# A change to a kernel

A Trainium2 kernel in raw Bass. Each change is traced through the code before it is run; then its result is given, and at the end why.

## The inputs

From the reference program:

~~~python
kernel_name = 'mk_recurrent_d1_jaxref_r4_9cc255'
~~~

The reference program's inputs, by name, type and shape:

~~~text
L0_attn_u: float32 [8, 1024, 256]
L0_attn_D: float32 [256]
L0_attn_Lambda_re: float32 [64]
L0_attn_Lambda_im: float32 [64]
L0_attn_log_dt: float32 [256]
L0_attn_W_re: float32 [256, 64]
L0_attn_W_im: float32 [256, 64]
L0_ffn_w_gate: float32 [704, 256]
L0_ffn_w_up: float32 [704, 256]
L0_ffn_w_down: float32 [256, 704]
~~~

## The kernel

This version passes the check below. Parts that the changes do not touch are left out, as marked.

~~~python
from contextlib import ExitStack
import numpy as np
import concourse.bass as bass
from concourse import mybir
F32 = mybir.dt.float32
F16 = mybir.dt.float16
BF16 = mybir.dt.bfloat16
U32 = mybir.dt.uint32
I32 = mybir.dt.int32
ALU = mybir.AluOpType
ACT = mybir.ActivationFunctionType
AX_X = mybir.AxisListType.X
AX_XY = mybir.AxisListType.XY
P = 128
SEQS, LSEQ, H = 8, 1024, 256
NT = SEQS * LSEQ // P
NP = NT // 2
BPS = LSEQ // P
TAPS = 128
NS = 64
I = 704
BLK = 16
NB = I // BLK
XB = H // BLK
KT = H // P
NC = 2 * (NB + XB)
RT = (I + P - 1) // P
NC11 = 2 * I // P
JO, JI = 8, 2
FH, FA = 4, 8
C2 = 2
NQ = H // C2
G8 = 8
EPS = 1e-5
TINY = 1e-12
SHRINK = 1.0 + 2.0 ** -22
XS = 2.0 ** 11
CS = 2.0 ** 8
MAGIC = 1.5 * 2.0 ** 23
SQ = 0.15625 * 2.0 ** 22
C0 = 1.375 * 2.0 ** 22
EXPONENT = 0x7F800000
EXP1 = 2.0 ** 23
PARTS = ((0, NQ // 2), (NQ // 2, NQ // 4 * 3), (NQ // 4 * 3, NQ))
class Steps:
    def __init__(self, eng, sem):
        self.eng, self.sem, self.n = eng, sem, 0
    def mark(self, ins):
        ins.then_inc(self.sem, 1)
        self.n = self.n + 1
        return ins
    def settle(self, upto=None):
        self.eng.wait_ge(self.sem, self.n if upto is None else upto)
def after(eng, sem, value):
    if not isinstance(value, int) or value > 0:
        eng.wait_ge(sem, value)
def build(nc, u, u_rev, D, Lre, Lim, logdt, Wre, Wim, wg, wu, wd, out):
    kpad = nc.dram_tensor("kpad", (H, 2, 3 * P), F16)
# ... lines 59 to 61 left out
    with ExitStack() as ctx:
        ctx.enter_context(nc.allow_non_contiguous_dma(reason="a small load of D"))
        def sb(name, shape, dt):
            return ctx.enter_context(nc.sbuf_tensor(name, shape, dt))
        def sem(name):
            return ctx.enter_context(nc.semaphore(name))
# ... lines 68 to 72 left out
        id16 = sb("id16", [P, P], F16)
# ... lines 74 to 79 left out
        def carve(words):
            used[0] += words
            assert used[0] <= 14336
            return work[:, used[0] - words:used[0]]
        hilo = [carve(2 * I).bitcast(F16).rearrange("p (t c) -> p t c", t=2) for _ in range(2)]
        sg = carve(I)
        hT = [carve(I).bitcast(F16).rearrange("p (c t) -> p c t", c=NC11) for _ in range(2)]
        tpl_words = [carve(4 * 2 * P) for _ in range(2)]
        tpl = [words.bitcast(F16).rearrange("p (r c) -> p r c", c=2 * P) for words in tpl_words]
        LATE = used[0]
# ... lines 90 to 93 left out
        xhl = [xhl_words[:, 2 * H * i:2 * H * (i + 1)].bitcast(F16).rearrange("p (t c) -> p t c", t=2) for i in range(2)]
        xT_words = carve(4 * H)
        xT = [xT_words[:, 2 * H * i:2 * H * (i + 1)].bitcast(F16).rearrange("p (t c k) -> p t c k", t=2, c=4) for i in range(2)]
# ... lines 97 to 101 left out
        def small(words):
            su[0] += words
            assert su[0] <= 864
            return sm[:, su[0] - words:su[0]]
        HB, XH = slice(0, 2 * NB), slice(2 * NB, NC)
# ... lines 107 to 113 left out
        ps = ctx.enter_context(nc.psum_tensor("ps", [P, 4096], F32))
        p_gu = ps[:, 0:2 * I]
        p_hT = ps[:, 1536:1536 + I].bitcast(F16).rearrange("p (c t) -> p c t", c=NC11)
        p_hT2 = ps[:, 0:I].bitcast(F16).rearrange("p (c t) -> p c t", c=NC11)
        p_dn2 = ps[:, 3072:3072 + H]
        p_dn = ps[:, 2560:3072].rearrange("p (t h) -> p t h", t=2)
        p_cv = ps[:, 3072:3584].rearrange("p (c t) -> p c t", c=G8)
        rs_p, fl_p = (ps[:, 3584 + NC * i:3584 + NC * i + NC] for i in range(2))
        p_xT = ps[:, 1536:2048].bitcast(F16).rearrange("p (t c k) -> p t c k", t=2, c=4)
        yv = xh[:, :, :, :, :].rearrange("p q a t c -> p (q a t c)").bitcast(F32).rearrange(
            "p (q t c) -> p q t c", q=NQ, t=NT)
        def by_two(tiles):
            return tiles.rearrange("p t (q c) -> p t q c", c=C2)
        def x_part(part, g):
            return xh[:, :, part, bass.ds(g * 4, 4), :].rearrange("p q t c -> p t q c")
# ... lines 129 to 150 left out
        k_pad = sem("k_pad")
        k_zero = sem("k_zero")
        k_split = sem("k_split")
        k_dram = sem("k_dram")
        w_blk = sem("w_blk")
        k_max = sem("k_max")
        k_all = sem("k_all")
# ... lines 158 to 171 left out
        w_ca = sem("w_ca")
# ... lines 173 to 183 left out
        x_n = sem("x_n")
        x_r = sem("x_r")
        x_hl = sem("x_hl")
        x_tp = sem("x_tp")
        x_tc = sem("x_tc")
        t_in = [sem(f"t_in{i}") for i in range(2)]
        cv_h = sem("cv_h")
        cv_e = sem("cv_e")
        gu_p = sem("gu_p")
# ... lines 193 to 200 left out
        hl_v = sem("hl_v")
        hT_p = sem("hT_p")
        hT_a = sem("hT_a")
        dn_p = sem("dn_p")
# ... lines 205 to 213 left out
        RW = RT * H
        WW = 2 * RW + 2 * I
        scr, late = [0], [LATE - 1024]
        def scratch(words):
            scr[0] += words
            assert scr[0] <= LATE - 1024
            return work[:, scr[0] - words:scr[0]]
        def lasting(words):
            late[0] += words
            assert late[0] <= LATE
            return work[:, late[0] - words:late[0]]
# ... lines 225 to 259 left out
        W_MATS = ((0, nbk), (nbk, 2 * nbk), (2 * nbk, WW // BLK))
        W_COLS = (slice(0, RW), slice(RW, 2 * RW), slice(2 * RW, WW))
# ... lines 262 to 268 left out
        def by_block(words, b0, b1):
            sc = wrs[:, b0:b1].rearrange("p (b k) -> p b k", k=1).to_broadcast([P, b1 - b0, BLK])
            return words.rearrange("p (b k) -> p b k", k=BLK), sc
        def part_of(cols, out, part, width, scale):
            q = r_f16[:, cols, :].rearrange("p (t b) k -> p t (b k)", b=width // BLK)
            o = out[:, :, part * width:(part + 1) * width]
            sc = scale[:, cols, :].rearrange("p c (o i) -> p c o i", o=1)
            return q, o, sc.to_broadcast([P, cols.stop - cols.start, JO, JI])
        def columns(x, ch):
            return slice(0 if ch else 2 * NB, NC if x else 2 * NB)
        def pieces(x, ch):
            c = columns(x, ch)
            if not ch:
                return [c]
            middle = NC // 2 if x else NB
            return [slice(0, middle), slice(middle, c.stop)]
        def pieces_before(it):
            return 2 * it + 1 if not isinstance(it, int) or it > 0 else it + 2
        C_GATE, C_FLOOR, C_DOWN, C_CONV, C_ROUND = range(5)
# ... lines 288 to 292 left out
        DOWN_BANK = [512 * b for b in (4, 5, 6, 4, 5)]
# ... lines 294 to 299 left out
        NF = NT // 4
        S_CONV = NP // 4
        PAIRS = (H // G8) // 3
        S_TAIL = S_CONV + 2 * PAIRS
        def groups_before(it):
            return min((it - S_CONV) // 2 * 3 + (it - S_CONV) % 2 * 2, H // G8) if it > S_CONV else 0
        def groups_of(it):
            return groups_before(it + 1) - groups_before(it)
        PEEL = 4
        FIRST = NT // 4 - 2
        OPEN = [min(it for it in range(NP) if groups_before(it + 1) >= q1 * C2 // G8) for q0, q1 in PARTS]
        @block.sync
        def _(sp):
            def load_x(p, par):
                after(sp, x_r, p - 1)
                sp.dma_start(xin[1 - par], u_t[:, bass.ds(p * 2, 2), :]).then_inc(x_in[par], 16)
            sp.dma_start(dt, bass.AP(logdt.tensor, logdt.offset, [[0, P], [1, H]])).then_inc(s_small, 16)
            for m, w in enumerate((Lre, Lim)):
                dst = (lre, lim)[m]
                for half in range(2):
                    sp.dma_start(dst[64 * half:64 * half + 64, :], w.rearrange("(n o) -> n o", o=1)).then_inc(s_small, 16)
            for m, w in enumerate((Wre, Wim)):
                for half in range(2):
                    sp.dma_start(wn[:, m, :, 64 * half:64 * half + 64],
                                 w.rearrange("(t p) n -> p t n", p=P)).then_inc(s_wn, 16)
            sp.wait_ge(s_const, 2)
            sp.dma_start(dk[0:P:FA, :], D.rearrange("(o g) -> o g", g=16)).then_inc(s_d, 16)
            for m, w in enumerate((wg, wu)):
                base = wraw[:, m * RW:(m + 1) * RW].rearrange("p (t k) -> p t k", k=H)
                sp.dma_start(base[:, 0:RT - 1, :], w[0:(RT - 1) * P, :].rearrange("(t p) k -> p t k", p=P)).then_inc(s_w, 16)
                sp.dma_start(base[0:I - (RT - 1) * P, RT - 1, :], w[(RT - 1) * P:I, :]).then_inc(s_w, 16)
            sp.dma_start(wraw[:, 2 * RW:].rearrange("p (t i) -> p t i", t=2),
                         wd.rearrange("(t p) i -> p t i", p=P)).then_inc(s_w, 16)
            for i in range(4):
                sp.dma_start(gbuf[:, 16 * i:16 * i + 16, :], urev[:, 16 * i:16 * i + 16, :]).then_inc(s_xa[i], 16)
            for p in range(2):
                load_x(p, p)
            sp.wait_ge(k_zero, 1)
            for lo in (0, 2 * P - 1):
                w = P - 1 if lo == 0 else P
                sp.dma_start(kpad.ap()[:, :, lo:lo + w].rearrange("(p a) b i -> p (a b) i", p=P),
                             zero.bitcast(F16).rearrange("p (r i) -> p r i", i=P)[:, :, 0:w]).then_inc(k_pad, 16)
            load_x(2, 0)
            sp.dma_start(u_last, u_t[:, NT - 2:NT, :]).then_inc(u_in, 16)
            def store_filter():
                sp.wait_ge(k_split, 2)
                for part, src in enumerate((kh, kl)):
                    for a in range(8):
                        sp.dma_start(
                            bass.AP(kpad, part * 3 * P + P - 1 + 16 * a, [[16 * 6 * P, 16], [6 * P, 16], [1, 16]]),
                            src[a:P:FA, :].rearrange("p (g b) -> p g b", b=16)).then_inc(k_dram, 16)
            def load_t(n, par):
                after(sp, cv_h, n - 1)
                sp.dma_start(tpl[par], bass.AP(kpad, n * (4 * 6 * P), [[1, P], [3 * P, 8], [1, 2 * P]])
                             ).then_inc(t_in[par], 16)
            def copy_input(i):
                rows = LSEQ if i < SEQS - 1 else LSEQ - 2 * P
                sp.dma_start(out[i:i + 1, 0:rows], u[i:i + 1, 0:rows]).then_inc(o_in, 16)
            for it in range(PEEL):
                load_x(it + 3, (it + 1) % 2)
                if it == 2:
                    store_filter()
                copy_input(it)
            for it in range(PEEL, S_CONV):
                load_x(it + 3, (it + 1) % 2)
                copy_input(it)
            sp.wait_ge(k_pad, 32)
            sp.wait_ge(k_dram, 16 * 16)
            sp.wait_ge(w_ca, 13)
            load_t(0, 0)
            sp.wait_ge(x_hl, 2 * S_CONV + 4)
            load_t(1, 1)
            with sp.Fori(0, PAIRS - 1) as q:
                for par in range(2):
                    load_x(q * 2 + (S_CONV + par + 3), 1 - par)
                    for k in range(4 - 2 * par):
                        load_t(q * 6 + (4 * par + k + 2), k % 2)
            for it in range(S_TAIL - 2, NP - 3):
                load_x(it + 3, (it + 1) % 2)
                for n in range(2 * groups_before(it) + 2, min(2 * groups_before(it + 1) + 2, H // 4)):
                    load_t(n, n % 2)
            for n in range(2 * groups_before(NP - 3) + 2, H // 4):
                load_t(n, n % 2)
            for n in range(2):
                sp.wait_ge(f_t, n + 1)
                sp.dma_start(out_t[:, NT - 2 + n:NT - 1 + n, :], gbuf[:, NT - 2 + n:NT - 1 + n, :]).then_inc(f_st, 16)
            sp.wait_ge(f_st, 32)
        @block.gpsimd
        def _(pool):
# ... lines 389 to 401 left out
            def tables(it, x, ch):
                cols = columns(x, ch)
                pool.wait_ge(b6_v, it + 1)
                after(pool, hl_v, it - 1)
                pool.wait_ge(x_hl, it * 2 + 4 if x else 2 * NP)
                if ch:
                    after(pool, p2_v, it - 1)
# ... lines 409 to 427 left out
            def a_low(g):
                pool.wait_ge(a_hi, g + 1)
                nc.gpsimd.tensor_tensor(x_part(1, g), by_two(gbuf[:, 4 * g:4 * g + 4, :]), x_part(0, g), ALU.subtract
                                        ).then_inc(a_lp, 1)
            def gated(n, part):
                q0, q1 = PARTS[part]
                pool.wait_ge(g_a, n * 4 + 4)
                pool.wait_ge(cv_e, q1 * C2 // G8)
                gc = by_two(gbuf[:, 4 * n:4 * n + 4, :])[:, :, q0:q1, :]
                yc = yv[:, q0:q1, 4 * n:4 * n + 4, :].rearrange("p q t c -> p t q c")
                nc.gpsimd.tensor_tensor(gc, gc, yc, ALU.mult).then_inc(f_p, 1)
            def add_out(t0, t1):
                nc.gpsimd.dma_start(out_t[:, t0:t1, :], gbuf[:, t0:t1, :], accum_op=ALU.add).then_inc(f_out, 16)
# ... lines 441 to 470 left out
            for it in range(NP):
                tables(it, it < NP - 2, it >= 1)
                if it < NP - 2:
                    pool.wait_ge(x_hl, 2 * (it + 3))
                else:
                    pool.wait_ge(hl_v, it)
                if it < S_CONV:
                    a_low(it * 2)
# ... lines 479 to 488 left out
        def _(act):
            def a_scale(g):
                for t in range(4):
                    tile = gbuf[:, bass.ds(g * 4 + t, 1), :].rearrange("p o h -> p (o h)")
                    ins = nc.scalar.activation(tile, tile, ACT.Identity, scale=rs_c[:, bass.ds(g * 4 + t, 1)],
                                               bias=nm_c[:, bass.ds(g * 4 + t, 1)])
                ins.then_inc(a_xs, 1)
            def a_high(g, count):
                act.wait_ge(a_xs, count)
                if isinstance(g, int) and g == 0:
                    act.wait_ge(k_max, 1)
                    act.wait_ge(w_ca, 13)
                nc.scalar.activation(x_part(0, g), by_two(gbuf[:, bass.ds(g * 4, 4), :]), ACT.Copy).then_inc(a_hi, 1)
            def x_norm(p, par):
                act.wait_ge(x_in[par], (p - par) * 8 + 16)
                for t in range(2):
                    tile = xin[1 - par][:, t, :]
                    ins = nc.scalar.activation(tile, tile, ACT.Identity, scale=rstd[:, bass.ds(p * 2 + t, 1)],
                                               bias=nmr[:, bass.ds(p * 2 + t, 1)])
                ins.then_inc(x_n, 1)
            def x_copy(p, par):
                act.wait_ge(x_tp, p + 1)
                after(act, gu_p, p * 2 - 2)
                nc.scalar.copy(xT[par], p_xT).then_inc(x_tc, 1)
            def h_copy(n, par, src=p_hT):
                act.wait_ge(hT_p, n + 1)
                after(act, dn_p, n - 1)
                nc.scalar.copy(hT[par], src).then_inc(hT_a, 1)
            def silu_gate(m):
                act.wait_ge(gu_p, m + 1)
                after(act, h_v, m)
                nc.scalar.activation(sg, p_gu[:, 0:I], ACT.Silu, scale=con[:, C_GATE:C_GATE + 1]).then_inc(sg_a, 1)
            def silu_out(n, t, par, src=None):
                act.wait_ge(dn_p, n + 1)
                nc.scalar.activation(gbuf[:, bass.ds(n, 1), :].rearrange("p o h -> p (o h)"),
                                     p_dn[:, t, :] if src is None else src, ACT.Silu,
                                     scale=gsc[par][:, t:t + 1]).then_inc(g_a, 1)
            def square(it, pp, x, ch, n):
                if n == 0:
                    after(act, hl_v, it - 1)
                    after(act, x_hl, it * 2 + 4 if x else 2 * NP)
                c = pieces(x, ch)[n]
                act.wait_ge(v_v, pieces_before(it) + (n + 1))
                nc.scalar.activation(d_bf[:, c], by_blk[pp][:, c], ACT.Square,
                                     scale=float(SQ ** 0.5)).then_inc(sq_a, 1)
            def down_scale(p, par):
                act.wait_ge(p2_v, p + 1)
                after(act, g_a, p * 2 - 2)
                nc.scalar.activation(gsc[par], p2, ACT.Copy, scale=con[:, C_DOWN:C_DOWN + 1]).then_inc(gs_a, 1)
            def y_copy(c8):
                act.wait_ge(cv_h, c8 * 2 + 2)
                nc.scalar.activation(yv[:, bass.ds(c8 * 4, 4), :, :].rearrange("p q t c -> p q c t"),
                                     p_cv.rearrange("p (q c) t -> p q c t", c=C2), ACT.Copy,
                                     scale=con[:, C_CONV:C_CONV + 1]).then_inc(cv_e, 1)
            def step(it, par, x, xt, xn, gu, ch, td, a2=False, cv=0, c0=None, td1=True, first=True):
                if td:
                    h_copy(it * 2 - 4, 0)
                if a2 and first:
                    a_scale(it * 2)
                if gu and first:
                    silu_gate(it * 2)
                square(it, 1 - par, x, ch, 0)
                if ch:
                    square(it, 1 - par, x, ch, 1)
                if td and td1:
                    if a2:
                        after(act, a_lp, it)
                    silu_out(it * 2 - 5, 1, 1 - par)
                if xt:
                    x_copy(it + 1, 1 - par)
                if cv:
                    y_copy(c0)
                if xn:
                    x_norm(it + 3, 1 - par)
                if gu:
                    silu_gate(it * 2 + 1)
                if td:
                    h_copy(it * 2 - 3, 1)
                if a2:
                    if not first:
                        a_scale(it * 2)
                    scaled = it + 7 if isinstance(it, int) and it < 2 else it + (NT // 8 + 1)
                    a_high(it * 2, scaled)
                    a_high(it * 2 + 1, scaled)
                if td:
                    if a2:
                        act.wait_ge(a_lp, it)
                    silu_out(it * 2 - 4, 0, par)
                if ch:
                    down_scale(it - 1, 1 - par)
                if cv == 2:
                    y_copy(c0 + 1)
# ... lines 581 to 587 left out
            for i in range(4):
                act.wait_ge(*((k_row, i + 1) if i < 3 else (k_row4, 1)))
                nc.scalar.activation(kk[:, 8 * i:8 * i + 8, :], uu[:, 8 * i:8 * i + 8, :], ACT.Identity,
                                     bias=phi[:, 3:4]).then_inc(k_turn, 1)
# ... lines 592 to 610 left out
            def weights_out(ns):
                for n in ns:
                    act.wait_ge(w_tr, n + 1)
                    src, dst = w_out[n]
                    nc.scalar.copy(dst, src).then_inc(w_ca, 1)
            def high(m):
                act.wait_ge(w_g, m + 1)
                nc.scalar.copy(gu_hi[m], wraw[:, W_COLS[m]]).then_inc(w_h, 1)
            high(0)
            act.wait_ge(k_pad, 32)
            x_norm(1, 1)
            high(1)
            weights_out(range(0, 6))
            square(-2, 1, True, False, 0)
            weights_out(range(6, 8))
            x_copy(0, 0)
            act.wait_ge(w_g, 3)
            for k in range(2):
                nc.scalar.copy(dn_hi[k], dn_src).then_inc(w_h, 1)
            square(-1, 0, True, False, 0)
            weights_out(range(8, 11))
            x_norm(2, 0)
            act.wait_ge(w_lo, 3)
            silu_gate(0)
            weights_out(range(11, 13))
            x_copy(1, 1)
            for it in range(PEEL):
                step(it, it % 2, True, it >= 1, True, True, it >= 1, it >= 2, a2=True, td1=it >= 3, first=it >= 1)
                if it == 1:
                    for n in range(6, 8):
                        a_scale(2 * n + 1)
            with act.Fori(0, (S_CONV - PEEL) // 2) as q:
                for par in range(2):
                    step(q * 2 + (PEEL + par), par, True, True, True, True, True, True, a2=True)
            act.wait_ge(con_ok, 1)
            with act.Fori(0, PAIRS) as q:
                for par in range(2):
                    step(q * 2 + (S_CONV + par), par, True, True, True, True, True, True, cv=2 - par, c0=q * 3 + 2 * par)
            for it in range(S_TAIL, NP - 2):
                step(it, it % 2, True, True, it < NP - 3, True, True, True, cv=groups_of(it), c0=groups_before(it))
            step(NP - 2, 0, False, True, False, True, True, True)
            step(NP - 1, 1, False, False, False, True, True, True)
            step(NP, 0, False, False, False, False, True, True)
            silu_out(NT - 3, 1, 0)
            for t in range(2):
                h_copy(NT - 2 + t, t, (p_hT, p_hT2)[t])
# ... lines 657 to 659 left out
        def _(dve):
            own = Steps(dve, dve_n)
            V = nc.vector
            def scales(it, pp, x, ch):
                cols = columns(x, ch)
                if x:
                    dve.wait_ge(x_n, it + 3)
                if ch:
                    dve.wait_ge(h_v, it * 2)
                own.mark(V.tensor_reduce(bm[:, cols], by_blk[pp][:, cols], AX_X, ALU.max,
                                         apply_absolute_value=True))
                own.settle()
                own.mark(V.scalar_tensor_tensor(s_[:, cols], bm[:, cols], SHRINK / 6.0, fl[:, cols], ALU.mult, ALU.max))
                own.settle()
                own.mark(V.reciprocal(rs[:, cols], s_[:, cols]))
# ... lines 675 to 692 left out
            def inverse(pp, x, ch, rs=rs):
                own.settle()
                for c in pieces(x, ch):
                    v = by_blk[pp][:, c]
                    sc = rs[:, c].rearrange("p (c k) -> p c k", k=1).to_broadcast([P, c.stop - c.start, BLK])
                    V.tensor_tensor(v, v, sc, ALU.mult).then_inc(v_v, 1)
            def h_largest(it):
                own.settle()
                after(dve, gs_a, it - 1)
                own.mark(V.tensor_reduce(mt, s_[:, HB].rearrange("p (t b) -> p t b", t=2), AX_X, ALU.max))
                own.settle()
                V.tensor_scalar(p2.bitcast(U32), mt.bitcast(U32), EXPONENT, None, ALU.bitwise_and).then_inc(p2_v, 1)
            def h_normalise(it):
                dve.wait_ge(p2_v, it)
                own.mark(V.reciprocal(ti, p2))
                own.settle()
                sh = s_[:, HB].rearrange("p (t b) -> p t b", t=2)
                return V.tensor_tensor(sh, sh, ti.rearrange("p (t o) -> p t o", o=1).to_broadcast([P, 2, NB]), ALU.mult)
            def twice(cols):
                return s_[:, cols].rearrange("p (c i) -> p c i", i=1).to_broadcast([P, cols.stop - cols.start, JI])
            def scale_hi(cols):
                own.settle()
                own.mark(V.tensor_scalar(shi[:, cols, :], twice(cols), XS, None, ALU.mult))
                own.settle()
            def scale_lo(cols):
                own.mark(V.scalar_tensor_tensor(slo[:, cols, :], twice(cols), XS, shi[:, cols, :], ALU.mult, ALU.subtract))
            def round_a(it, pp, n, c):
                dve.wait_ge(sq_a, pieces_before(it) + (n + 1))
                v = by_blk[pp][:, c]
                own.mark(V.scalar_tensor_tensor(v, d_bf[:, c], C0, v, ALU.add, ALU.subtract))
            def round_b(pp, c, seen):
                own.settle(seen)
                return V.scalar_tensor_tensor(r_f16[:, c], d_bf[:, c], C0, by_blk[pp][:, c], ALU.add, ALU.subtract)
            def x_parts(p, par):
                dve.wait_ge(x_r, p + 1)
                after(dve, x_tp, p - 1)
                for part, scale in enumerate((shi, slo)):
                    q, o, sc = part_of(XH, xhl[par], part, H, scale)
                    V.tensor_tensor(o, q, sc, ALU.mult).then_inc(x_hl, 1)
            def x_first(p):
                scales(p - 2, 1 - p, True, False)
                inverse(1 - p, True, False)
            def x_second(p):
                scale_hi(XH)
                scale_lo(XH)
                round_a(p - 2, 1 - p, 0, XH)
                round_b(1 - p, XH, own.n).then_inc(x_r, 1)
                own.settle()
            def h_mult(m, t, par):
                dve.wait_ge(sg_a, m + 1)
                V.tensor_tensor(vb[par][:, I * t:I * t + I], sg, p_gu[:, I:2 * I], ALU.mult).then_inc(h_v, 1)
            def h_parts(p, par, only=(0, 1)):
                own.settle()
                after(dve, hT_p, p * 2 - 2)
                t0, t1 = only[0], only[-1] + 1
                for part, scale in enumerate((shi, slo)):
                    q, o, sc = part_of(slice(NB * t0, NB * t1), hilo[par][:, t0:t1], part, I, scale)
                    ins = V.tensor_tensor(o, q, sc, ALU.mult)
                    own.mark(ins) if part == 0 else ins.then_inc(hl_v, 1)
            own.mark(V.memset(fl[:, XH], TINY))
            own.mark(V.memset(fl[:, HB], 0.0))
# ... lines 754 to 787 left out
            for m, (a, b) in enumerate(W_MATS):
                ins = V.tensor_reduce(mxi[:, m:m + 1], wbm[:, a:b], AX_X, ALU.max)
                own.mark(ins) if m < 2 else ins.then_inc(w_max, 1)
            dve.wait_ge(k_wn, 1)
            V.tensor_copy(wt, ps[:, 0:512].rearrange("p (m h) -> p m h", m=2)).then_inc(k_wt, 1)
            def statistics(i):
                dve.wait_ge(s_xa[i], 16)
                for t in range(NT // 4 * i, NT // 4 * (i + 1)):
                    own.mark(V.bn_stats(stt[:, t * 6:t * 6 + 6], gbuf[:, t, :]))
            def largest_of_rows(made, n, done):
                dve.wait_ge(made, 1)
                own.mark(V.tensor_reduce(mrow[0:n, 0:1], p_row[0:n, :], AX_X, ALU.max))
                own.settle()
                V.tensor_copy(row[0:n, :], mrow[0:n, 0:1].to_broadcast([n, P])).then_inc(done, 1)
# ... lines 802 to 815 left out
            def powers(cols):
                own.mark(V.tensor_scalar(mxo[:, cols], p_all[:, cols], 1e-30, None, ALU.max))
                own.settle()
                own.mark(V.tensor_scalar(mp2[:, cols].bitcast(U32), mxo[:, cols].bitcast(U32), EXPONENT, None,
                                         ALU.bitwise_and))
                own.settle()
                own.mark(V.reciprocal(minv[:, cols], mp2[:, cols]))
# ... lines 823 to 849 left out
            own.mark(V.tensor_copy(rstd[:], ps[:, 0:NT]))
            V.tensor_copy(nmr[:], ps[:, NT:2 * NT]).then_inc(ln_ok, 1)
            dve.wait_ge(k_aw, 1)
            a1 = uu[:, 16:24, :]
# ... lines 854 to 861 left out
            def round_matrix(m):
                v, d = wraw[:, W_COLS[m]], w_d16[m]
                dve.wait_ge(w_sq, m + 1)
                own.settle()
                own.mark(V.scalar_tensor_tensor(v, d, C0, v, ALU.add, ALU.subtract))
                own.settle()
                own.mark(V.scalar_tensor_tensor(v, d, C0, v, ALU.add, ALU.subtract))
                own.settle()
                q, sc = by_block(v, W_MATS[m][0], W_MATS[m][1])
                V.tensor_tensor(q, q, sc, ALU.mult).then_inc(w_g, 1)
            def low(m):
                lo, src, hi = ((gu_lo[0], wraw[:, W_COLS[0]], gu_hi[0]), (gu_lo[1], wraw[:, W_COLS[1]], gu_hi[1]),
                               (dn_lo, dn_src, dn_hi[0]))[m]
                dve.wait_ge(w_h, m + 1)
                V.tensor_tensor(lo, src, hi, ALU.subtract).then_inc(w_lo, 1)
# ... lines 877 to 912 left out
            def step(it, par, x, gu, ch, first=True):
                pp = 1 - par
                cols, parted = columns(x, ch), pieces(x, ch)
                scales_and_largest(it, pp, x, ch)
                inverse(pp, x, ch, rs_p)
                if gu and first:
                    h_mult(it * 2, 0, par)
                for n, c in enumerate(parted):
                    round_a(it, pp, n, c)
                last = round_b(pp, cols, own.n)
                dve.wait_ge(tb_p, it + 1)
                if x:
                    last.then_inc(x_r, 1)
                else:
                    own.mark(last)
                if ch:
                    if x:
                        dve.wait_ge(x_r, it + 3)
                    h_parts(it - 1, pp)
                if x:
                    own.settle()
                    x_parts(it + 2, par)
                if gu:
                    h_mult(it * 2 + 1, 1, par)
# ... lines 937 to 944 left out
            def loop(s0, s1):
                start = own.n
                with dve.Fori(0, (s1 - s0) // 2) as q:
                    for par in range(2):
                        own.n = q * (2 * per_step) + (start + par * per_step)
                        step(q * 2 + (s0 + par), par, True, True, True)
                own.n = start + per_step * (s1 - s0)
# ... lines 952 to 964 left out
            def gate_y(t0, t1):
                dve.wait_ge(g_a, t1)
                gc = by_two(gbuf[:, t0:t1, :])
                return V.tensor_tensor(gc, gc, yv[:, :, t0:t1, :].rearrange("p q t c -> p t q c"), ALU.mult)
# ... lines 969 to 977 left out
        def _(pe):
            T = nc.tensor
            pe.wait_ge(s_wn, 16 * 4)
            pe.wait_ge(k_zero, 1)
            for m in range(2):
                for t in range(2):
                    last = T.transpose(ps[:, 256 * m + 128 * t:256 * m + 128 * t + 128], wn[:, m, t, :], id32)
            last.then_inc(k_wn, 1)
            pe.wait_ge(w_max, 1)
            T.transpose(p_row[0:3, :], mxi[:, 0:3], id32).then_inc(w_row, 1)
# ... lines 988 to 990 left out
            pe.wait_ge(k_wt, 1)
            T.matmul(ps[:, 0:2 * NT], flip, rn_r, start=True, stop=True).then_inc(fl_ok, 1)
            pe.wait_ge(k_af, 1)
            pe.wait_ge(ln_ok, 1)
            f4 = fmat.rearrange("p (b j h) g -> p j b h g", b=16, h=FH)
            for g in range(16):
                for j in range(FH):
                    last = T.matmul(p_k[32 * j:32 * j + 32, 64 * g:64 * g + 64],
                                    amat[:, P * g + 32 * j:P * g + 32 * j + 32], f4[:, j, :, :, g], start=True, stop=True)
            last.then_inc(k_mm, 1)
            def transposed_gate_up(n):
                mat, part, k = n // 4, n // 2 % 2, n % 2
                pe.wait_ge((w_h, w_lo)[part], mat + 1)
                src = (st_hi, st_lo)[part].rearrange("p (m t k c) -> p m t k c", m=2, t=RT, k=KT)
                dst = w_out[n][0]
                for t in range(RT):
                    w = min(P, I - t * P)
                    last = T.transpose(dst[:, t * P:t * P + w], src[0:w, mat, t, k, :], id16[0:w, 0:w])
                last.then_inc(w_tr, 1)
            def transposed_down(n):
                pe.wait_ge(*((w_h, 4) if n < 3 else (w_lo, 3)))
                src, c0, chunks = (sd_hi, 4 * n, NC11) if n < 3 else (sd_lo, 4 * (n - 3), RT)
                dst = ps[:, DOWN_BANK[n]:DOWN_BANK[n] + 512].bitcast(F16).rearrange("p (c h) -> p c h", h=H)
                for c in range(c0, min(c0 + 4, chunks)):
                    for t in range(2):
                        last = T.transpose(dst[:, c - c0, t * P:t * P + P], src[:, t, c * P:c * P + P], id16[:])
                last.then_inc(w_tr, 1)
            for n in range(0, 8):
                if n >= 5:
                    pe.wait_ge(w_ca, n - 4)
                transposed_gate_up(n)
            def x_transpose(p, par):
                pe.wait_ge(x_hl, p * 2 + 2)
                after(pe, x_tc, p)
                after(pe, hT_a, p * 2 - 5)
                for t in range(2):
                    for c in range(4):
                        last = T.transpose(p_xT[:, t, c, :], xhl[par][:, t, c * P:c * P + P], id16[:])
                last.then_inc(x_tp, 1)
            def gate_up(m, t, par, first):
                if first is not None:
                    pe.wait_ge(x_tc, first)
                after(pe, h_v, m)
                spans = [(0, 512), (512, 1024), (1024, 2 * I)]
                todo = [(0, 0), (0, 1), (1, 0), (1, 1), (2, 0), (3, 0)]
                for n, (c, part) in enumerate(todo):
                    for a, b in spans:
                        last = T.matmul(p_gu[:, a:b], xT[par][:, t, c, :], wgu[:, part, c % 2, a:b],
                                        start=(n == 0), stop=(n == len(todo) - 1))
                last.then_inc(gu_p, 1)
            def h_transpose(n, t, par, dst=p_hT, copied=None):
                after(pe, hT_a, n if dst is p_hT else n - 1)
                if copied is not None:
                    pe.wait_ge(x_tc, copied)
                for c in range(NC11):
                    last = T.transpose(dst[:, c, :], hilo[par][:, t, c * P:c * P + P], id16[:])
                last.then_inc(hT_p, 1)
            def down(n, t, dst=None):
                dst = p_dn[:, t, :] if dst is None else dst
                pe.wait_ge(hT_a, n + 1)
                if dst is not p_dn2:
                    after(pe, g_a, n)
                for c in range(NC11):
                    T.matmul(dst, hT[t][:, c, :], wdh[:, c, :], start=(c == 0), stop=False)
                for c in range(RT):
                    last = T.matmul(dst, hT[t][:, c, :], wdl[:, c, :], start=False, stop=(c == RT - 1))
                last.then_inc(dn_p, 1)
            def conv(c8, half):
                pe.wait_ge(t_in[half], c8 * 16 + 16)
                if half == 0:
                    after(pe, cv_e, c8)
                for c in range(4):
                    col = xh[:, (c8 * 4 + half * 2) + c // 2, :, :, c % 2]
                    dst = p_cv[:, 4 * half + c, :]
                    dst1 = dst.rearrange("p (s b) -> p s b", b=BPS)[:, :, 1:BPS]
                    for n, (tp, xp) in enumerate(((0, 0), (0, 1), (1, 0))):
                        T.matmul(dst, tpl[half][:, 2 * c + tp, 0:P], col[:, xp, :],
                                 start=(n == 0), stop=False)
                    for n, (tp, xp) in enumerate(((0, 0), (0, 1), (1, 0))):
                        before = col[:, xp, :].rearrange("p (s b) -> p s b", b=BPS)[:, :, 0:BPS - 1]
                        last = T.matmul(dst1, tpl[half][:, 2 * c + tp, P:2 * P], before, start=False, stop=(n == 2))
                last.then_inc(cv_h, 1)
            def step(it, par, x, gu, td, cv=0):
                if td:
                    pe.wait_ge(hl_v, it - 1)
                    h_transpose(it * 2 - 4, 0, par, copied=min(it + 1, NP))
                if gu:
                    gate_up(it * 2, 0, par, it + 1)
                if x:
                    x_transpose(it + 1, 1 - par)
                if cv:
                    pe.wait_ge(a_lp, NT // 4)
                    conv(groups_before(it), 0)
                if td and it > 2:
                    down(it * 2 - 5, 1)
                if cv:
                    conv(groups_before(it), 1)
                if gu:
                    gate_up(it * 2 + 1, 1, par, None)
                if td:
                    h_transpose(it * 2 - 3, 1, par, copied=it + 2 if x else None)
                if cv == 2:
                    conv(groups_before(it) + 1, 0)
                if td:
                    down(it * 2 - 4, 0)
                if cv == 2:
                    conv(groups_before(it) + 1, 1)
            x_transpose(0, 0)
            pe.wait_ge(w_ca, 8)
            gate_up(0, 0, 0, 1)
            pe.wait_ge(w_pad, 1)
# ... lines 1102 to 1107 left out
            pe.wait_ge(k_one, 1)
            T.transpose(p_all[:, 3:4], row[0:1, :], id32[0:1, 0:1]).then_inc(k_all, 1)
            pe.wait_ge(w_ca, 9)
            transposed_down(3)
            pe.wait_ge(w_ca, 10)
            transposed_down(4)
            x_transpose(1, 1)
            gate_up(1, 1, 0, None)
            pe.wait_ge(w_ca, 13)
            for it in range(1, NP - 1):
                step(it, it % 2, True, True, it >= 2, groups_of(it) if it >= S_CONV else 0)
            step(NP - 1, 1, False, True, True)
            step(NP, 0, False, False, True)
            down(NT - 3, 1)
            for t in range(2):
                pe.wait_ge(hl_v, NP + t)
                h_transpose(NT - 2 + t, t, 1, (p_hT, p_hT2)[t])
            for t in range(2):
                down(NT - 2 + t, t, (None, p_dn2)[t])
_INS = ["L0_attn_u", "L0_attn_D", "L0_attn_Lambda_re", "L0_attn_Lambda_im", "L0_attn_log_dt", "L0_attn_W_re",
        "L0_attn_W_im", "L0_ffn_w_gate", "L0_ffn_w_up", "L0_ffn_w_down"]
def kernel(**inputs):
# ... lines 1130 to 1136 left out
    for name in _INS:
        a = arrays[name]
        args.append(nc.dram_tensor(name, a.shape, mybir.dt.from_np(a.dtype), kind="ExternalInput").ap())
    arrays["u_rev"] = rev
    args.insert(1, nc.dram_tensor("u_rev", rev.shape, F32, kind="ExternalInput").ap())
    out = nc.dram_tensor("out", (SEQS, LSEQ, H), F32, kind="ExternalOutput").ap()
# ... lines 1143 to 1146 left out
~~~

## The check

Each version is built for the chip and then run in the instruction-level simulator with its race detector on. The run must end, and the outputs must be finite and agree with the reference within bounds. A version can fail by a data race, a semaphore race, a deadlock, NaN or inf, wrong values, a read of memory that it has not written, or a refusal by the build. The simulator fills memory that was never written with NaN and refuses most reads of bytes that still belong to an earlier tile.

## Change 1, to the kernel above

~~~diff
--- before.py
+++ after.py
@@ -119,7 +119,6 @@
         p_dn = ps[:, 2560:3072].rearrange("p (t h) -> p t h", t=2)
         p_cv = ps[:, 3072:3584].rearrange("p (c t) -> p c t", c=G8)
         rs_p, fl_p = (ps[:, 3584 + NC * i:3584 + NC * i + NC] for i in range(2))
-        p_xT = ps[:, 1536:2048].bitcast(F16).rearrange("p (t c k) -> p t c k", t=2, c=4)
         yv = xh[:, :, :, :, :].rearrange("p q a t c -> p (q a t c)").bitcast(F32).rearrange(
             "p (q t c) -> p q t c", q=NQ, t=NT)
         def by_two(tiles):
@@ -184,8 +183,8 @@
         x_n = sem("x_n")
         x_r = sem("x_r")
         x_hl = sem("x_hl")
-        x_tp = sem("x_tp")
-        x_tc = sem("x_tc")
+        x_td = sem("x_td")
+        h_td = sem("h_td")
         t_in = [sem(f"t_in{i}") for i in range(2)]
         cv_h = sem("cv_h")
         cv_e = sem("cv_e")
@@ -355,31 +354,43 @@
             def copy_input(i):
                 rows = LSEQ if i < SEQS - 1 else LSEQ - 2 * P
                 sp.dma_start(out[i:i + 1, 0:rows], u[i:i + 1, 0:rows]).then_inc(o_in, 16)
-            for it in range(PEEL):
-                load_x(it + 3, (it + 1) % 2)
+            def x_transpose(p):
+                sp.wait_ge(x_hl, p * 2 + 2)
+                after(sp, gu_p, p * 2 - 2)
+                sp.dma_start_transpose(xT[p % 2].rearrange("p t c k -> p (t c) k"),
+                                       xhl[p % 2].rearrange("p t c -> p (t c)")).then_inc(x_td, 16)
+            def h_transpose(n):
+                sp.wait_ge(hl_v, n // 2 + 1)
+                after(sp, dn_p, n - 1)
+                sp.dma_start_transpose(hT[n % 2], hilo[n // 2 % 2][:, n % 2, :]).then_inc(h_td, 16)
+            x_transpose(0)
+            sp.wait_ge(k_all, 1)
+            x_transpose(1)
+            for it in range(NP + 1):
+                if 1 <= it < NP - 1:
+                    x_transpose(it + 1)
+                if it >= 2:
+                    h_transpose(it * 2 - 4)
+                if it < NP - 3:
+                    load_x(it + 3, (it + 1) % 2)
                 if it == 2:
                     store_filter()
-                copy_input(it)
-            for it in range(PEEL, S_CONV):
-                load_x(it + 3, (it + 1) % 2)
-                copy_input(it)
-            sp.wait_ge(k_pad, 32)
-            sp.wait_ge(k_dram, 16 * 16)
-            sp.wait_ge(w_ca, 13)
-            load_t(0, 0)
-            sp.wait_ge(x_hl, 2 * S_CONV + 4)
-            load_t(1, 1)
-            with sp.Fori(0, PAIRS - 1) as q:
-                for par in range(2):
-                    load_x(q * 2 + (S_CONV + par + 3), 1 - par)
-                    for k in range(4 - 2 * par):
-                        load_t(q * 6 + (4 * par + k + 2), k % 2)
-            for it in range(S_TAIL - 2, NP - 3):
-                load_x(it + 3, (it + 1) % 2)
-                for n in range(2 * groups_before(it) + 2, min(2 * groups_before(it + 1) + 2, H // 4)):
+                if it < S_CONV:
+                    copy_input(it)
+                if it == S_CONV:
+                    load_t(1, 1)
+                tiles = [n for n in range(2 * groups_before(it) + 2, 2 * groups_before(it + 1) + 2) if n < H // 4]
+                for n in tiles[:1]:
                     load_t(n, n % 2)
-            for n in range(2 * groups_before(NP - 3) + 2, H // 4):
-                load_t(n, n % 2)
+                if it >= 2:
+                    h_transpose(it * 2 - 3)
+                for n in tiles[1:]:
+                    load_t(n, n % 2)
+                if it == S_CONV - 1:
+                    sp.wait_ge(k_pad, 32)
+                    sp.wait_ge(k_dram, 16 * 16)
+                    sp.wait_ge(w_ca, 13)
+                    load_t(0, 0)
             for n in range(2):
                 sp.wait_ge(f_t, n + 1)
                 sp.dma_start(out_t[:, NT - 2 + n:NT - 1 + n, :], gbuf[:, NT - 2 + n:NT - 1 + n, :]).then_inc(f_st, 16)
@@ -506,13 +517,9 @@
                     ins = nc.scalar.activation(tile, tile, ACT.Identity, scale=rstd[:, bass.ds(p * 2 + t, 1)],
                                                bias=nmr[:, bass.ds(p * 2 + t, 1)])
                 ins.then_inc(x_n, 1)
-            def x_copy(p, par):
-                act.wait_ge(x_tp, p + 1)
-                after(act, gu_p, p * 2 - 2)
-                nc.scalar.copy(xT[par], p_xT).then_inc(x_tc, 1)
             def h_copy(n, par, src=p_hT):
-                act.wait_ge(hT_p, n + 1)
-                after(act, dn_p, n - 1)
+                act.wait_ge(hT_p, n - (NT - 3))
+                act.wait_ge(dn_p, n - 1)
                 nc.scalar.copy(hT[par], src).then_inc(hT_a, 1)
             def silu_gate(m):
                 act.wait_ge(gu_p, m + 1)
@@ -540,9 +547,7 @@
                 nc.scalar.activation(yv[:, bass.ds(c8 * 4, 4), :, :].rearrange("p q t c -> p q c t"),
                                      p_cv.rearrange("p (q c) t -> p q c t", c=C2), ACT.Copy,
                                      scale=con[:, C_CONV:C_CONV + 1]).then_inc(cv_e, 1)
-            def step(it, par, x, xt, xn, gu, ch, td, a2=False, cv=0, c0=None, td1=True, first=True):
-                if td:
-                    h_copy(it * 2 - 4, 0)
+            def step(it, par, x, xn, gu, ch, td, a2=False, cv=0, c0=None, td1=True, first=True):
                 if a2 and first:
                     a_scale(it * 2)
                 if gu and first:
@@ -554,16 +559,12 @@
                     if a2:
                         after(act, a_lp, it)
                     silu_out(it * 2 - 5, 1, 1 - par)
-                if xt:
-                    x_copy(it + 1, 1 - par)
                 if cv:
                     y_copy(c0)
                 if xn:
                     x_norm(it + 3, 1 - par)
                 if gu:
                     silu_gate(it * 2 + 1)
-                if td:
-                    h_copy(it * 2 - 3, 1)
                 if a2:
                     if not first:
                         a_scale(it * 2)
@@ -623,7 +624,6 @@
             weights_out(range(0, 6))
             square(-2, 1, True, False, 0)
             weights_out(range(6, 8))
-            x_copy(0, 0)
             act.wait_ge(w_g, 3)
             for k in range(2):
                 nc.scalar.copy(dn_hi[k], dn_src).then_inc(w_h, 1)
@@ -633,24 +633,23 @@
             act.wait_ge(w_lo, 3)
             silu_gate(0)
             weights_out(range(11, 13))
-            x_copy(1, 1)
             for it in range(PEEL):
-                step(it, it % 2, True, it >= 1, True, True, it >= 1, it >= 2, a2=True, td1=it >= 3, first=it >= 1)
+                step(it, it % 2, True, True, True, it >= 1, it >= 2, a2=True, td1=it >= 3, first=it >= 1)
                 if it == 1:
                     for n in range(6, 8):
                         a_scale(2 * n + 1)
             with act.Fori(0, (S_CONV - PEEL) // 2) as q:
                 for par in range(2):
-                    step(q * 2 + (PEEL + par), par, True, True, True, True, True, True, a2=True)
+                    step(q * 2 + (PEEL + par), par, True, True, True, True, True, a2=True)
             act.wait_ge(con_ok, 1)
             with act.Fori(0, PAIRS) as q:
                 for par in range(2):
-                    step(q * 2 + (S_CONV + par), par, True, True, True, True, True, True, cv=2 - par, c0=q * 3 + 2 * par)
+                    step(q * 2 + (S_CONV + par), par, True, True, True, True, True, cv=2 - par, c0=q * 3 + 2 * par)
             for it in range(S_TAIL, NP - 2):
-                step(it, it % 2, True, True, it < NP - 3, True, True, True, cv=groups_of(it), c0=groups_before(it))
-            step(NP - 2, 0, False, True, False, True, True, True)
-            step(NP - 1, 1, False, False, False, True, True, True)
-            step(NP, 0, False, False, False, False, True, True)
+                step(it, it % 2, True, it < NP - 3, True, True, True, cv=groups_of(it), c0=groups_before(it))
+            step(NP - 2, 0, False, False, True, True, True)
+            step(NP - 1, 1, False, False, True, True, True)
+            step(NP, 0, False, False, False, True, True)
             silu_out(NT - 3, 1, 0)
             for t in range(2):
                 h_copy(NT - 2 + t, t, (p_hT, p_hT2)[t])
@@ -725,7 +724,7 @@
                 return V.scalar_tensor_tensor(r_f16[:, c], d_bf[:, c], C0, by_blk[pp][:, c], ALU.add, ALU.subtract)
             def x_parts(p, par):
                 dve.wait_ge(x_r, p + 1)
-                after(dve, x_tp, p - 1)
+                after(dve, x_td, p * 16 - 16)
                 for part, scale in enumerate((shi, slo)):
                     q, o, sc = part_of(XH, xhl[par], part, H, scale)
                     V.tensor_tensor(o, q, sc, ALU.mult).then_inc(x_hl, 1)
@@ -743,7 +742,7 @@
                 V.tensor_tensor(vb[par][:, I * t:I * t + I], sg, p_gu[:, I:2 * I], ALU.mult).then_inc(h_v, 1)
             def h_parts(p, par, only=(0, 1)):
                 own.settle()
-                after(dve, hT_p, p * 2 - 2)
+                after(dve, h_td, p * 32 - 32)
                 t0, t1 = only[0], only[-1] + 1
                 for part, scale in enumerate((shi, slo)):
                     q, o, sc = part_of(slice(NB * t0, NB * t1), hilo[par][:, t0:t1], part, I, scale)
@@ -1019,17 +1018,9 @@
                 if n >= 5:
                     pe.wait_ge(w_ca, n - 4)
                 transposed_gate_up(n)
-            def x_transpose(p, par):
-                pe.wait_ge(x_hl, p * 2 + 2)
-                after(pe, x_tc, p)
-                after(pe, hT_a, p * 2 - 5)
-                for t in range(2):
-                    for c in range(4):
-                        last = T.transpose(p_xT[:, t, c, :], xhl[par][:, t, c * P:c * P + P], id16[:])
-                last.then_inc(x_tp, 1)
             def gate_up(m, t, par, first):
                 if first is not None:
-                    pe.wait_ge(x_tc, first)
+                    pe.wait_ge(x_td, first * 16)
                 after(pe, h_v, m)
                 spans = [(0, 512), (512, 1024), (1024, 2 * I)]
                 todo = [(0, 0), (0, 1), (1, 0), (1, 1), (2, 0), (3, 0)]
@@ -1038,16 +1029,13 @@
                         last = T.matmul(p_gu[:, a:b], xT[par][:, t, c, :], wgu[:, part, c % 2, a:b],
                                         start=(n == 0), stop=(n == len(todo) - 1))
                 last.then_inc(gu_p, 1)
-            def h_transpose(n, t, par, dst=p_hT, copied=None):
-                after(pe, hT_a, n if dst is p_hT else n - 1)
-                if copied is not None:
-                    pe.wait_ge(x_tc, copied)
+            def h_transpose(n, t, par, dst):
                 for c in range(NC11):
                     last = T.transpose(dst[:, c, :], hilo[par][:, t, c * P:c * P + P], id16[:])
                 last.then_inc(hT_p, 1)
             def down(n, t, dst=None):
                 dst = p_dn[:, t, :] if dst is None else dst
-                pe.wait_ge(hT_a, n + 1)
+                pe.wait_ge(*((h_td, n * 16 + 16) if n < NT - 2 else (hT_a, n - (NT - 3))))
                 if dst is not p_dn2:
                     after(pe, g_a, n)
                 for c in range(NC11):
@@ -1070,14 +1058,9 @@
                         before = col[:, xp, :].rearrange("p (s b) -> p s b", b=BPS)[:, :, 0:BPS - 1]
                         last = T.matmul(dst1, tpl[half][:, 2 * c + tp, P:2 * P], before, start=False, stop=(n == 2))
                 last.then_inc(cv_h, 1)
-            def step(it, par, x, gu, td, cv=0):
-                if td:
-                    pe.wait_ge(hl_v, it - 1)
-                    h_transpose(it * 2 - 4, 0, par, copied=min(it + 1, NP))
+            def step(it, par, gu, td, cv=0):
                 if gu:
                     gate_up(it * 2, 0, par, it + 1)
-                if x:
-                    x_transpose(it + 1, 1 - par)
                 if cv:
                     pe.wait_ge(a_lp, NT // 4)
                     conv(groups_before(it), 0)
@@ -1087,15 +1070,12 @@
                     conv(groups_before(it), 1)
                 if gu:
                     gate_up(it * 2 + 1, 1, par, None)
-                if td:
-                    h_transpose(it * 2 - 3, 1, par, copied=it + 2 if x else None)
                 if cv == 2:
                     conv(groups_before(it) + 1, 0)
                 if td:
                     down(it * 2 - 4, 0)
                 if cv == 2:
                     conv(groups_before(it) + 1, 1)
-            x_transpose(0, 0)
             pe.wait_ge(w_ca, 8)
             gate_up(0, 0, 0, 1)
             pe.wait_ge(w_pad, 1)
@@ -1111,13 +1091,12 @@
             transposed_down(3)
             pe.wait_ge(w_ca, 10)
             transposed_down(4)
-            x_transpose(1, 1)
             gate_up(1, 1, 0, None)
             pe.wait_ge(w_ca, 13)
             for it in range(1, NP - 1):
-                step(it, it % 2, True, True, it >= 2, groups_of(it) if it >= S_CONV else 0)
-            step(NP - 1, 1, False, True, True)
-            step(NP, 0, False, False, True)
+                step(it, it % 2, True, it >= 2, groups_of(it) if it >= S_CONV else 0)
+            step(NP - 1, 1, True, True)
+            step(NP, 0, False, True)
             down(NT - 3, 1)
             for t in range(2):
                 pe.wait_ge(hl_v, NP + t)
~~~

### Trace

1. Hunks in order.
- The PSUM view `p_xT` (words 1536..2047, bank 3) goes.
- `x_tp`, `x_tc` become `x_td` and `h_td`.
- SP gains `x_transpose` and `h_transpose`: DMA transposes from `xhl`, `hilo` into `xT`, `hT`. The SP loops are rebuilt for `it` 0..32.
- ACT loses `x_copy` and all but the last two `h_copy` calls; `xt` leaves `step`.
- DVE waits on `x_td >= p*16-16` and `h_td >= p*32-32`.
- PE loses `x_transpose` and the steady `h_transpose`. `gate_up` waits `x_td`; `down` waits `h_td` for n < 62.

2. Shapes and operands. `xhl[par]` is 512 words, so [128, 1024] F16; `xT[par]` is [128, 8, 128] F16. `hilo[..][:, t, :]` is [128, 1408], and `hT` is [128, 11, 128], with 11*128 = 1408. The data is 2-byte, partitions are 128, the destination is SBUF and the issuer is SP. The Trainium skill (DMA: Bandwidth & Descriptors) asks for HWDGE, a 2-byte dtype, partitions in multiples of 16, an SBUF destination and 32-byte alignment. The sizes are multiples of 32 bytes; some base allocations are left out. No refusal is visible. Only SP issues transposes in the printed lines, so no second transpose stream appears.

3. Can early `xT` or `hT` writes hit bytes still in use? `x_transpose(0)` needs `x_hl >= 2`. `x_parts(0)` follows `x_r`, and `round_a` follows `square(-2)`, which ACT runs after `k_pad` 32 and `weights_out(range(0, 6))`. Thus the kpad transfers are finished. `h_transpose(0)` needs `hl_v >= 1`: h_parts(0) sits in DVE step 1, behind `h_v >= 2`, so behind `sg_a >= 2`. ACT is then past all 13 weight copies, and PE past `transposed_down(4)`. The printed weight users are ordered before `hT` is written. Aliases in the left-out declarations cannot be settled.

4. Does the new SP order block? At it=1, `x_transpose(2)` needs x_hl 6 and gu_p 2. PE reaches gate_up(1) without transpose 2; DVE x_parts(2) needs x_td 16. At a middle trip it=10, `h_transpose(16)` needs dn_p 15, meaning down(14), which PE runs in step 9. `h_transpose(17)` needs dn_p 16, meaning down(15) in PE step 10, which needs only h_td 256. For the filter at it=8, groups_before is 0: load_t(1) comes first, and load_t(2) needs cv_h 1 from conv(0,0), which precedes down(11). Later tiles follow `h_transpose(13)`, and PE down(12) has its transpose issued. No cycle appears. At it=32 SP issues n=60 and 61.

5. The old guard `x_hl >= 2*S_CONV+4` = 20 before load_t(1): at it=8 SP has already passed `x_transpose(9)`, whose wait is 9*2+2 = 20. The guard survives. load_t(0) keeps its k_pad, k_dram and w_ca waits at it=7.

6. The tail. h_copy(62) waits hT_p 62-61 = 1 and dn_p 61; h_copy(63) waits 2 and 62. down(62) and down(63) wait hT_a 1 and 2. `p_hT2` covers words 0..703 of the gate output; PE waits `hl_v >= NP+1`, after h_mult, which itself waits `sg_a` for silu_gate's read of that output. DVE's last h_parts waits h_td 31*32-32 = 960, the total for n=0..59, the last users of hilo[1]. These counts agree.

7. Does each count on `x_td` identify one transfer? x_transpose(0) adds 16, and SP waits `k_all >= 1` before x_transpose(1). The printed PE k_all increment follows gate_up(0), which waited x_td 16, so this first pair is separated there.

8. The next pair: x_transpose(1) and x_transpose(2) both increment x_td. SP does not wait x_td between them. It waits `x_r >= 2` through load_x(3), then `x_hl >= 6` and `gu_p >= 2`. x_parts(2) waits only x_td 16, which transfer 0 supplied. gu_p 2 comes from gate_up(0) and gate_up(1), both reading xT[0]; `gate_up(1, 1, 0, None)` has no x_td wait. Could anything else require transfer 1 to have landed? Its first PE consumer is gate_up(2), with x_td 32, and its first DVE release is x_parts(3), also 32. Neither is required by x_transpose(2). So transfer 1 can still be in flight when transfer 2 starts.

9. What can meet x_td >= 32? Transfer 0 gave 16; transfers 1 and 2 each give 16 in pieces. Any 16 of those 32 pieces satisfy it. The Trainium skill (DMA: Bandwidth & Descriptors) says completion is not FIFO per issuing engine and warns that two in-flight DMAs sharing a semaphore let such a wait pass early. The same SP queue does not repair this. gate_up(2) could read an unfinished xT[1], and x_parts(3) could overwrite xhl[1] under its read.

10. Does `h_td` repeat it? h_transpose(0) needs hl_v 1; h_transpose(1) also needs hl_v 1, while `after(sp, dn_p, 0)` emits nothing. Between them SP has load_x(5), store_filter and copy_input, none requiring h_td. down(0) waits h_td 16, which either transfer's pieces can fill. For middle n=20, dn_p 19 proves down(18), so h_td 19*16, leaving transfer 19 free to overlap transfer 20. The ambiguity is systematic. By contrast, the filter loads use `t_in[par]`: load_t(n) waits for conv n-2, which already consumed the previous load on that semaphore.

11. Weighing: shapes, tail counts and deadlock order hold in the printed lines. The fault is the shared x_td and h_td with two transfers outstanding. It is first met at x_td 32 or h_td 16, and exists in the ordering graph whatever the timing. The unordered xT/xhl accesses are its consequence, so a semaphore race is the forecast. Left-out aliases and the transpose builder's checks keep some uncertainty.

Verdict before the run: it fails with a semaphore race (chance of passing: 23 in 100).

### Result

The version failed with a semaphore race.

~~~text
SemaphoreRace: SP (I-90) increments semaphore 162:x_td from 32 to 48 and is not ordered after PE (I-3145)'s wait for it >= 32, which can be met by SP (I-84) (incremented it to 32) and also by this update: on hardware the wait may pass after either.
~~~

## Trying a fix

Step 9 found it, step 10 the `h_td` twin: SP I-84 is transfer 1 (16 to 32), I-90 transfer 2 (32 to 48), and PE I-3145 is `gate_up(2)` waiting for 32. Each buffer parity needs its own semaphore, on `h_td` too; DVE must await both halves.

~~~diff
--- before.py
+++ after.py
@@ -184,6 +184,6 @@
         x_r = sem("x_r")
         x_hl = sem("x_hl")
-        x_td = sem("x_td")
-        h_td = sem("h_td")
+        x_td = [sem(f"x_td{i}") for i in range(2)]
+        h_td = [sem(f"h_td{i}") for i in range(2)]
         t_in = [sem(f"t_in{i}") for i in range(2)]
         cv_h = sem("cv_h")
@@ -359,9 +359,9 @@
                 after(sp, gu_p, p * 2 - 2)
                 sp.dma_start_transpose(xT[p % 2].rearrange("p t c k -> p (t c) k"),
-                                       xhl[p % 2].rearrange("p t c -> p (t c)")).then_inc(x_td, 16)
+                                       xhl[p % 2].rearrange("p t c -> p (t c)")).then_inc(x_td[p % 2], 16)
             def h_transpose(n):
                 sp.wait_ge(hl_v, n // 2 + 1)
                 after(sp, dn_p, n - 1)
-                sp.dma_start_transpose(hT[n % 2], hilo[n // 2 % 2][:, n % 2, :]).then_inc(h_td, 16)
+                sp.dma_start_transpose(hT[n % 2], hilo[n // 2 % 2][:, n % 2, :]).then_inc(h_td[n % 2], 16)
             x_transpose(0)
             sp.wait_ge(k_all, 1)
@@ -725,5 +725,5 @@
             def x_parts(p, par):
                 dve.wait_ge(x_r, p + 1)
-                after(dve, x_td, p * 16 - 16)
+                after(dve, x_td[par], (p - par) * 8)
                 for part, scale in enumerate((shi, slo)):
                     q, o, sc = part_of(XH, xhl[par], part, H, scale)
@@ -743,5 +743,6 @@
             def h_parts(p, par, only=(0, 1)):
                 own.settle()
-                after(dve, h_td, p * 32 - 32)
+                for i in range(2):
+                    after(dve, h_td[i], p * 16 - 16)
                 t0, t1 = only[0], only[-1] + 1
                 for part, scale in enumerate((shi, slo)):
@@ -1021,5 +1022,5 @@
             def gate_up(m, t, par, first):
                 if first is not None:
-                    pe.wait_ge(x_td, first * 16)
+                    pe.wait_ge(x_td[par], (first - 1 - par) * 8 + 16)
                 after(pe, h_v, m)
                 spans = [(0, 512), (512, 1024), (1024, 2 * I)]
@@ -1036,5 +1037,5 @@
             def down(n, t, dst=None):
                 dst = p_dn[:, t, :] if dst is None else dst
-                pe.wait_ge(*((h_td, n * 16 + 16) if n < NT - 2 else (hT_a, n - (NT - 3))))
+                pe.wait_ge(*((h_td[t], (n - t) * 8 + 16) if n < NT - 2 else (hT_a, n - (NT - 3))))
                 if dst is not p_dn2:
                     after(pe, g_a, n)
~~~

Transfer p on `x_td[p % 2]` now follows `x_hl` and `gu_p`, hence both waits for transfer p-2. Transfer n on `h_td[n % 2]` follows `dn_p >= n-1`, hence `down(n-2)` and the increments the DVE wait counts. Totals match: 256 at `gate_up(62)`, 496 at `down(60)`, 480 at the last `h_parts`. Two more semaphores are needed. Aliases in left-out lines, or a data fault the first message hid, remain the main risk; passing is likelier. Chance of passing: 77 in 100.

The patched version passed the check.

The run confirms the split semaphores in the simulator; the patched version was not run on a chip. It cures the fault: only the semaphores and the counts waited for change, and adjacent transfers may still overlap. `h_td` was never reported or mended alone, so that half rests on the code. The 480 at the last `h_parts` rests on left-out DVE lines. Nothing of the change is given up.

## Why change 1 failed

The Trainium skill (DMA: Bandwidth & Descriptors) gives the rule: one semaphore per in-flight slot. A chip could be harmed too, since completion there is not FIFO per issuing engine and PE may read an unfinished `xT[1]`. Before the change PE transposed in program order, and one ACT copy at a time incremented `x_tc`, in order.

The trace in hindsight. Steps 7 to 9 decided it, and they hold. Step 10's `h_td` twin follows from the code but was not reported; the patched version has neither fault. One clause of step 4 is false: down(15) does not need only h_td 256, since `after(pe, g_a, n)` also makes it wait for g_a 15, and conv(3, 0) stands before it in PE's order. The filter tile for that conv is issued at it=9, so the step's conclusion stands. Steps 3 and 6 rested partly on left-out lines: the aliases, the body of `scales_and_largest` and the DVE tail. The patched version leaves the transpose operands, buffers and SP order unchanged, so its pass settles the doubt about builder refusal, and those about aliases and deadlock for the simulator only.

To carry over. When an in-order compute step becomes DMA transfers into alternating buffers, check for each wait that every increment it does not count is ordered after the wait or after the increments it counts. Where a wait needs one transfer and the next one on that semaphore is ordered only after the transfer before it, as here, one semaphore per buffer restores that order.
